# A change to a kernel

A Trainium2 kernel in raw Bass. Each change is traced through the code before it is run; then its result is given, and at the end why.

## The inputs

The reference program's inputs, by name, type and shape:

~~~text
x: float32 [6250, 512]
src: int32 [100000]
dst: int32 [100000]
L0_gnn_W_self1: float32 [512, 512]
L0_gnn_W_neigh1: float32 [512, 512]
L0_gnn_b1: float32 [512]
L0_gnn_W_self2: float32 [512, 512]
L0_gnn_W_neigh2: float32 [512, 512]
L0_gnn_b2: float32 [512]
L0_ffn_Wg: float32 [512, 8]
L0_ffn_W1: float32 [8, 512, 512]
L0_ffn_b1: float32 [8, 512]
L0_ffn_W2: float32 [8, 512, 512]
L0_ffn_b2: float32 [8, 512]
L0_ffn_gamma: float32 [8, 512]
L0_ffn_beta: float32 [8, 512]
~~~

## The kernel

This version passes the check below. Parts that the changes do not touch are left out, as marked.

~~~python
from contextlib import ExitStack
import numpy as np
import concourse.bass as bass
from concourse import mybir
F32 = mybir.dt.float32
F32R = mybir.dt.float32r
F16 = mybir.dt.float16
BF16 = mybir.dt.bfloat16
I32 = mybir.dt.int32
U32 = mybir.dt.uint32
ALU = mybir.AluOpType
ACT = mybir.ActivationFunctionType
AX = mybir.AxisListType
P = 128
N, D, E = 6250, 512, 100000
NE = 8
KC = D // P
# ... lines 18 to 39 left out
LN_ROWS = 4
LN_CH = -(-N // (P * LN_ROWS))
LN_BUF = 4
LN_IN = 5
LN_LEFT = N - (LN_CH - 1) * P * LN_ROWS
assert 0 < LN_LEFT <= P
# ... lines 46 to 56 left out
NB = NE * KC
def start_of(g):
    return min(g * P, LAST)
def build(nc, x, src, dst, w_self1, w_neigh1, b1, w_self2, w_neigh2, b2, Wg, W1, eb1, W2, eb2, gamma, beta, out):
    xn_d = nc.dram_tensor("xn_scratch", (N, 2 * D), F16, kind="Internal").ap()
    h1_d = nc.dram_tensor("h1_scratch", (N, 2 * D), F16, kind="Internal").ap()
    xn2_d = nc.dram_tensor("xn2_scratch", (N, D), F32, kind="Internal").ap()
    gate_d = nc.dram_tensor("gate_scratch", (N, NE), F32, kind="Internal").ap()
    wsplit_d = nc.dram_tensor("expert_weights_scratch", (NB, P, 2, 2, D), F32, kind="Internal").ap()
    with ExitStack() as ctx:
# ... lines 67 to 112 left out
        b1T = sb("b1T", [P, NE, KC])
        b1_rows = sb("b1_rows", [NB, P])
        wts_all = sb("wts", [P, 4, 2, KC, D], F32R)
        wts = [wts_all[:, 2 * i:2 * i + 2] for i in range(2)]
        wts_e = wts_all[:].rearrange("p a h k n -> p (a h k n)").rearrange(
            "p (r k h m n) -> p r k h m n", r=2, k=KC, h=2, m=2)
        store_all = sb("store_all", [P, 32, D])
        rows, w_raw = store_all[:, 0:SLOTS].bitcast(F16), store_all[:, 24:32].rearrange("p (m k) n -> p m k n", m=2)
        raw_blocks = store_all[:, SLOTS:SLOTS + 2]
        bias_all = sb("bias", [2, 2, D], F32R)
        bias = [bias_all[:, i, :] for i in range(2)]
        wg_s = sb("wg_s", [P, KC, NE])
# ... lines 125 to 127 left out
        with ExitStack() as c1:
            ln_in = [store_all[:, i * LN_ROWS:(i + 1) * LN_ROWS] for i in range(LN_IN)]
            ln_out = [store_all[:, LN_IN * LN_ROWS:(LN_IN + 1) * LN_ROWS].bitcast(F16) if i < 1 else
                      sbc(c1, f"ln_out{i}", [P, LN_ROWS, 2 * D], F16)[:] for i in range(LN_BUF)]
# ... lines 132 to 158 left out
            bias_raw = sbc(c1, "bias_raw", [2, 2, D])
            bias_t = ln_out[1][0:2, 0:2, :].bitcast(F32)
# ... lines 161 to 181 left out
        with ExitStack() as c2:
# ... lines 183 to 185 left out
            pair = of_experts[:, 0:D].bitcast(F16)
            agg_s = of_experts[:, 2 * D:3 * D]
            self_t = of_experts[:, D:2 * D].bitcast(F16)
            aT = sbc(c2, "aT", [P, 2, KC, P], F32R)
            sT = sbc(c2, "sT", [P, 2, KC, P], F32R)
            x2_t = sbc(c2, "x2_t", [P, D])
            h_t = x2_t
            x_t, xn2_t = w_raw[:, 1, 0], w_raw[:, 1, 1]
            w_both = sbc(c2, "w_both", [P, 2, 2, D], F32R)
# ... lines 195 to 200 left out
            xT = w_raw[:, 1, 2].rearrange("p (k n) -> p k n", k=KC)
# ... lines 202 to 227 left out
        with ExitStack() as c3:
            m_x2, m_y2 = store_all[:, 13:15], store_all[:, 15:17]
            m_h, m_yb, m_n, m_ng = (store_all[:, i] for i in range(4))
            m_hr = store_all[:, 6].rearrange("p (k n) -> p k n", k=KC)
            gbb = store_all[:, 7:13].rearrange("p (r i) d -> p r i d", r=2)
            m_xT = sbc(c3, "m_xT", [P, 2, KC, P], F32R)
            m_hT = sbc(c3, "m_hT", [P, 2, KC, P], F32R)
# ... lines 235 to 272 left out
        s_ln_in = [sem(f"s_ln_in{i}") for i in range(LN_IN)]
# ... lines 274 to 278 left out
        s_ln_n = sem("s_ln_n")
        s_ln_out = sem("s_ln_out")
        s_bound = sem("s_bound")
        s_boundP = sem("s_boundP")
        s_xn = [sem(f"s_xn{i}") for i in range(LN_BUF)]
# ... lines 284 to 305 left out
        names = ("iota sel selx arr slot seg segx node rdeg0 rdeg evac aggT aggHi aggLo self selfT selfHi "
                 "selfLo selfUsed dense relu res store xt bst mv std rstd nmr xn2 xT xTc logit lg mx ix e01 mask both pref "
# ... lines 308 to 324 left out
        EXPERT = 16 * (2 * KC + 3)
# ... lines 326 to 341 left out
        def weights_lo(dve, n, par):
            for m in range(2):
                dve.wait_ge(s_whi, n * 2 + m + 1)
                dve.tensor_tensor(wts[par][:, m, 1], w_raw[:, m], wts[par][:, m, 0].bitcast(F32),
                                  ALU.subtract).then_inc(s_wlo, 1)
        def ln_part(t, c):
            return t[:, :] if c < LN_CH - 1 else t[0:LN_LEFT, 0:1]
        def ln_rows(c):
            return range(LN_ROWS if c < LN_CH - 1 else 1)
        def all_xn(eng):
            for i in range(LN_BUF):
                eng.wait_ge(s_xn[i], 16 * (len(range(i, LN_CH, LN_BUF)) + (i == (LN_CH - 1) % LN_BUF)))
        def biases(dve):
            dve.wait_ge(s_brow, 32)
            dve.wait_ge(s_xn[1], 16 * len(range(1, LN_CH, LN_BUF)))
# ... lines 357 to 371 left out
        def layer(eng, l, hooks, step=None, ahead=0, opening=None, tail=None, loop_end=None, early=None, drain=None):
# ... lines 373 to 378 left out
            def tile(g, p, more={}):
# ... lines 380 to 388 left out
                for k in range(ST + 1):
                    for f, d in hooks.get(k, []):
# ... lines 391 to 430 left out
            for g in range(NT, NT + max(d for fs in hooks.values() for _, d in fs)):
                for k in sorted(hooks):
                    for f, d in hooks[k]:
# ... lines 434 to 442 left out
        def own_rows(n):
            return (slice(DUP, DUP + EVEN), slice(DUP + EVEN, P)) if isinstance(n, int) and n == NT - 1 else \
                (slice(0, P),)
# ... lines 446 to 448 left out
        def _(sp):
            def chunk_of(t, c):
                r0 = c * P * LN_ROWS
                return t[r0:r0 + P * LN_ROWS, :].rearrange("(p j) d -> p j d", p=P) if c < LN_CH - 1 else \
                    t[r0:N, :].rearrange("(p j) d -> p j d", j=1)
            def parts(c):
                return (slice(0, P),) if c < LN_CH - 1 else (slice(0, EVEN), slice(EVEN, LN_LEFT))
            def load_chunk(c):
                for r in parts(c):
                    sp.dma_start(ln_part(ln_in[c % LN_IN], c)[r], chunk_of(x, c)[r]).then_inc(s_ln_in[c % LN_IN], 16)
            def store_chunk(c):
                sp.wait_ge(s_ln_out, c + 1)
                for r in parts(c):
                    sp.dma_start(chunk_of(xn_d, c)[r], ln_part(ln_out[c % LN_BUF], c)[r]).then_inc(s_xn[c % LN_BUF], 16)
# ... lines 463 to 467 left out
            for c in range(LN_IN):
# ... lines 469 to 472 left out
            for c in range(LN_CH):
                store_chunk(c)
                if c + LN_IN < LN_CH:
                    load_chunk(c + LN_IN)
                if c == 2:
                    load_set(0, w_neigh1, w_self1)
                    for i, b in enumerate((b1, b2)):
                        sp.dma_start(bias_raw[:, i], brow(b).to_broadcast([2, D])).then_inc(s_brow, 16)
            load_set(1, w_neigh2, w_self2)
            def load_expert(e, par, landed=None):
                for k in range(KC):
                    for h in range(2):
                        sp.dma_start(wts_e[:, par, k, h].bitcast(F32), wsplit_d[e * KC + k, :, h] if isinstance(e, int) else
                                     wsplit_d[bass.ds(e * KC + k, 1), :, h].rearrange("a p m n -> (a p) m n")) \
# ... lines 487 to 489 left out
            def load_rows_of(e, par):
                at = (lambda t: t[e:e + 1]) if isinstance(e, int) else (lambda t: t[bass.ds(e, 1)])
                for i, d in enumerate((eb2, gamma, beta)):
                    sp.dma_start(gbb[:, par, i], at(d).to_broadcast([P, D])).then_inc(s_expert[par], 16)
# ... lines 494 to 526 left out
            sp.wait_ge(L[1]["dense"], NT)
            load_expert(1, 1)
            sp.wait_ge(s_expert[0], EXPERT)
            sp.sem_inc(s_wset, 1)
            sp.wait_ge(s_gate, GATED)
            sp.dma_start(gate_d[0:LAST + DUP, :].rearrange("(n p) e -> p n e", p=P), gm[:, 0:NT - 1, :]) \
                .then_inc(s_gate_st, 16)
            for r in own_rows(NT - 1):
                sp.dma_start(rows_at(gate_d, NT - 1)[r], gm[r, NT - 1, :]).then_inc(s_gate_st, 16)
            sp.wait_ge(s_expert[1], EXPERT)
            sp.sem_inc(s_wset, 1)
            sp.wait_ge(s_cnt, CNT_DONE)
            with sp.Fori(1, NE // 2) as e2:
                for par in range(2):
                    e = e2 * 2 + par
                    q = value(sp, tab_tiles[0:1, bass.ds(within(e - 1, NE), 1)], YT - 1)
                    alone(sp, M["y"], q + 1)
                    alone(sp, M["out"], q + 1)
                    load_expert(e, par, e2 * EXPERT)
                    load_rows_of(e, par)
                    alone(sp, s_expert[par], e2 * EXPERT + EXPERT)
                    sp.sem_inc(s_wset, 1)
        @block.gpsimd
        def _(pool):
            k = [0]
            def did(ins, wait=False):
                k[0] += 1
                ins.then_inc(s_const, 1)
                if wait:
                    pool.wait_ge(s_const, k[0])
            did(pool.memset(ed_i[:, 1, EB - 1, :], int(FAR)))
            did(pool.memset(ed_i[:, 0, EB - 1, :], 0))
            did(pool.iota(iota_i[:], pattern=[[1, P]], base=0, channel_multiplier=0))
            did(pool.iota(thr_i[:], pattern=[[P, NT]], base=0, channel_multiplier=0))
            did(pool.iota(tid_i[:], pattern=[[EP, EB]], base=0, channel_multiplier=1))
            did(pool.iota(rseli[:], pattern=[[1, 2]], base=0, channel_multiplier=1))
            did(pool.memset(eps_col[:], EPS))
            did(pool.memset(zero2[:].bitcast(F32), 0.0))
            did(pool.memset(one2[:].bitcast(F32), 1.0))
            did(pool.memset(up_col[:], UP))
            did(pool.memset(eps_up[:], EPS / (UP * UP)))
            did(pool.memset(onesq, 1.0))
            did(pool.memset(ident[:], 0.0), wait=True)
            did(pool.affine_select(out=ident[:], in_=ident[:], compare_op=ALU.not_equal, fill=1.0, base=0,
                                   pattern=[[-1, P]], channel_multiplier=1))
            did(pool.memset(upper[:], 1.0), wait=True)
            did(pool.affine_select(out=upper[:], in_=upper[:], compare_op=ALU.is_ge, fill=0.0, base=-1,
                                   pattern=[[1, P]], channel_multiplier=-1))
            did(pool.memset(srcT[:, ET:ETP], 0))
            did(pool.memset(dstT[:, ET:ETP], FAR))
            did(pool.memset(zero_row[:].bitcast(F32), 0.0))
            did(pool.iota(rank_i[:], pattern=[[0, NE], [P, TE]], base=0, channel_multiplier=1))
            did(pool.iota(col_i[:], pattern=[[P, COLS]], base=0, channel_multiplier=0))
            did(pool.iota(part_i[:], pattern=[[0, 1]], base=0, channel_multiplier=1))
            did(pool.iota(ecol_i[:], pattern=[[0, NE], [1, NE]], base=0, channel_multiplier=0))
            did(pool.iota(erow_i[:], pattern=[[1, NE], [0, NE]], base=0, channel_multiplier=0))
            assert k[0] == CONST
            pool.wait_ge(s_tab, TAB_DONE)
            all_xn(pool)
            for l, rows_d in ((0, xn_d), (1, h1_d)):
                S = L[l]
                if l == 1:
                    pool.iota(ebase_i[:], pattern=[[REGION, NE]], base=0, channel_multiplier=0).then_inc(s_const, 1)
                    pool.iota(tq_i[:], pattern=[[1, TQ]], base=0, channel_multiplier=0).then_inc(s_const, 1)
                    pool.wait_ge(L[0]["store"], STORED)
                for t in range(TT):
                    if l == 0 and t == 24:
                        pool.wait_ge(s_wset, 2)
                    if t >= SLOTS and t % BATCH == 0:
                        pool.wait_ge(S["slot"], t - SLOTS + BATCH)
                    elif t >= FLY - BATCH and t % BATCH == 0:
                        pool.wait_ge(S["arr"], t - FLY + BATCH)
                    pool.indirect_dma_start(
                        rows[:, t % SLOTS, :], None, rows_d,
                        bass.IndirectOffsetOnAxis(ap=srcT[:, t:t + 1], axis=0)).then_inc(s_rows[t % FLY], 16)
            def column(q):
                return lstq[:, q + AHEAD:q + AHEAD + 1] if isinstance(q, int) else lstq[:, bass.ds(q + AHEAD, 1)]
            def next_rows(q, half, landed):
                if landed is not None:
                    alone(pool, M["x"][half], landed)
                pool.tensor_copy(idx_x[:, half:half + 1], column(q)).then_inc(M["idx"], 1)
            def next_gates(q, half, landed):
                if landed is not None:
                    alone(pool, M["g"][half], landed)
                pool.tensor_copy(idx_g[:, half:half + 1], column(q)).then_inc(M["idxg"], 1)
            def next_places(q, half):
                pool.tensor_copy(idx_s[:, half:half + 1], column(q)).then_inc(M["idxs"], 1)
            def gather_x(q, half):
                if not (isinstance(q, int) and q < 2):
                    alone(pool, M["xT"], q - 1)
                alone(pool, M["idx"], q + 1)
                pool.indirect_dma_start(m_x2[:, half], None, xn2_d,
                                        bass.IndirectOffsetOnAxis(ap=idx_x[:, half:half + 1], axis=0)) \
                    .then_inc(M["x"][half], 16)
            def gather_gates(q, half):
                if not (isinstance(q, int) and q < 2):
                    alone(pool, M["gs"], q - 1)
                alone(pool, M["idxg"], q + 1)
                pool.indirect_dma_start(m_g[:, half * NE:(half + 1) * NE], None, gate_d,
                                        bass.IndirectOffsetOnAxis(ap=idx_g[:, half:half + 1], axis=0)) \
                    .then_inc(M["g"][half], 16)
            def scatter(q, half):
                if not (isinstance(q, int) and q == 0):
                    alone(pool, M["scat"], 16 * q)
                alone(pool, M["idxs"], q + 1)
                alone(pool, M["out"], q + 2)
                pool.indirect_dma_start(out, bass.IndirectOffsetOnAxis(ap=idx_s[:, half:half + 1], axis=0), m_y2[:, half], None,
                                        compute_op=ALU.add).then_inc(M["scat"], 16)
            def tile_m(q, half, pair):
                gather_x(q + 3, 1 - half)
                gather_gates(q, half)
                next_rows(q + 4, half, pair * 16 + 32)
                if not isinstance(q, int) or q >= 2:
# ... lines 640 to 682 left out
        def _(act):
# ... lines 684 to 700 left out
            def ln_norm(c):
                act.wait_ge(s_ln_b, c + 1)
                if c >= LN_BUF:
                    act.wait_ge(s_xn[c % LN_BUF], 16 * (c // LN_BUF))
                pn = slice(0, P if c < LN_CH - 1 else LN_LEFT)
                for j in ln_rows(c):
                    xj = ln_in[c % LN_IN][pn, j, :]
                    for to in (ln_out[c % LN_BUF][pn, j, 0:D], xj):
                        i = act.activation(to, xj, ACT.Identity,
                                           bias=ln_b[c % 2][pn, j:j + 1], scale=ln_r[c % 2][pn, j:j + 1])
                i.then_inc(s_ln_n, 1)
            ln_sqrt(0)
            for c in range(LN_CH):
                if c + 1 < LN_CH:
# ... lines 715 to 720 left out
            for l in range(2):
# ... lines 722 to 785 left out
                def agg_hi(n, p):
                    act.wait_ge(S["aggT"], n + 1)
                    act.wait_ge(S["dense"], n)
                    act.activation(aT[:, 0].rearrange("p k n -> p (k n)"), aT_p, ACT.Copy).then_inc(S["aggHi"], 1)
                def relu(n, p):
                    act.wait_ge(S["dense"], n + 1)
                    act.wait_ge(S["store"], n * 16)
                    act.activation(pair[:, 0:D], dense_p[p], ACT.Relu, scale=sc2[:, 0:1])
# ... lines 794 to 827 left out
                hooks = {1: [(evac, 1)], 2: [(store_res, 2)], 7: [(agg_hi, 1)], 15: [(self_hi, 0)], 16: [(load_self, -1)]}
                if l == 0:
                    hooks[17] = [(relu, 1)]
                else:
                    hooks.update({4: [(sqrt2, 2)], 6: [(norm2, 2)], 8: [(store_norm, 2)], 10: [(xT_copy, 2)], 3: [(load_x, 1)]})
                layer(act, l, hooks, early={4: [load_raw], 11: [expert_hi], 14: [store_split]} if l == 0 else None,
# ... lines 834 to 842 left out
            def h_relu(q, e):
                act.wait_ge(M["hT"], q + 1)
                act.wait_ge(M["hLo"], q)
                for k in range(KC):
# ... lines 847 to 894 left out
        def _(dve):
# ... lines 896 to 900 left out
                    dve.wait_ge(s_constv, kv[0])
            dve.wait_ge(s_const, CONST)
            didv(dve.tensor_copy(iota[:], iota_i[:]))
            didv(dve.tensor_copy(tid[:], tid_i[:]))
            didv(dve.tensor_copy(upper_r[:], upper[:]))
            didv(dve.tensor_copy(rsel[:, 0:1], rseli[:, 0:1]))
            didv(dve.tensor_scalar(rsel[:, 1:2], rseli[:, 1:2], -2.0, 3.0, ALU.mult, ALU.add))
            didv(dve.tensor_copy(thr_lo[:], thr_i[:]))
            didv(dve.tensor_copy(thr[:], thr_i[:]), wait=True)
            didv(dve.memset(thr[:, NT - 1:NT], float(LAST)), wait=True)
            didv(dve.tensor_scalar(thr_hi[:], thr_lo[:], float(P), None, ALU.add))
            didv(dve.tensor_copy(start_col[:, 0:NT], thr[:]))
            didv(dve.tensor_copy(start_col[:, NT:NT + 1], thr[:, 0:1]))
            didv(dve.memset(top2[:], 0.0))
            didv(dve.tensor_copy(rank0[:], rank_i[:]))
            didv(dve.tensor_copy(iota_c[:], col_i[:]))
            didv(dve.tensor_copy(part[:], part_i[:]))
            didv(dve.tensor_copy(ecol[:], ecol_i[:]))
            didv(dve.tensor_copy(erow[:], erow_i[:]))
            didv(dve.memset(nobody[:], 0.0), wait=True)
            didv(dve.tensor_tensor(tri[:], erow[:], ecol[:], ALU.is_ge))
            didv(dve.tensor_scalar(nobody[:, NT - 1:NT], part[:], float(DUP), float(P), ALU.is_lt, ALU.mult))
            didv(dve.tensor_scalar(idcode[:], thr[:], part[:, 0:1], -float(MID), ALU.add, ALU.add), wait=True)
            didv(dve.scalar_tensor_tensor(out=idcode[:, NT - 1:NT], in0=nobody[:, NT - 1:NT], scalar=0.0,
                                          in1=idcode[:, NT - 1:NT], op0=ALU.is_equal, op1=ALU.mult))
            didv(dve.memset(lstq[:], 0))
            didv(dve.tensor_copy(id_two[:], idcode[:, 0:2].unsqueeze(2).to_broadcast([P, 2, 2])))
            didv(dve.tensor_scalar(down[0][:], ident[:], 1.0 / UP, None, ALU.mult))
            didv(dve.memset(validq[:, 0:AHEAD], 0.0), wait=True)
            assert kv[0] == CONSTV
            kt = [0]
            def t(ins, wait=True):
                kt[0] += 1
                ins.then_inc(s_tab, 1)
                if wait:
                    dve.wait_ge(s_tab, kt[0])
            def ln_stats(c):
                dve.wait_ge(s_ln_in[c % LN_IN], 16 * (c // LN_IN + 1 + (c == LN_CH - 1)))
                pn = slice(0, P if c < LN_CH - 1 else LN_LEFT)
                for j in ln_rows(c):
                    i = dve.bn_stats(ln_bst[c % 2][pn, j, :], ln_in[c % LN_IN][pn, j, :])
                i.then_inc(s_ln_st, 1)
                dve.wait_ge(s_ln_st, c + 1)
                if c >= 2:
                    dve.wait_ge(s_ln_n, c - 1)
                for j in ln_rows(c):
                    i = dve.bn_aggr(ln_mv[c % 2][pn, j, :], ln_bst[c % 2][pn, j, :])
                i.then_inc(s_ln_mv, 1)
            def ln_scale(c):
                dve.wait_ge(s_ln_std, c + 1)
                if c >= 2:
                    dve.wait_ge(s_ln_n, c - 1)
                std, r, b = (ln_part(t[c % 2], c) for t in (ln_std, ln_r, ln_b))
                dve.reciprocal(r, std).then_inc(s_ln_r, 1)
                dve.wait_ge(s_ln_r, c + 1)
                dve.scalar_tensor_tensor(out=b, in0=ln_part(ln_mv[c % 2], c)[:, :, 0], scalar=-1.0,
                                         in1=r, op0=ALU.mult, op1=ALU.mult).then_inc(s_ln_b, 1)
            def ln_low(c):
                dve.wait_ge(s_ln_n, c + 1)
                pn = slice(0, P if c < LN_CH - 1 else LN_LEFT)
                for j in ln_rows(c):
                    half = ln_out[c % LN_BUF][pn, j, :]
                    i = dve.tensor_tensor(half[:, D:2 * D], ln_in[c % LN_IN][pn, j, :], half[:, 0:D], ALU.subtract)
                i.then_inc(s_ln_out, 1)
            kb = [0]
            def bstep(ins):
                kb[0] += 1
                ins.then_inc(s_bound, 1)
                dve.wait_ge(s_bound, kb[0])
            def bounds():
                dve.wait_ge(s_raw, 32)
                dve.wait_ge(s_brow, 32)
                weights = w_raw[:].rearrange("p m k n -> p (m k n)")
                dve.tensor_reduce(out=w_max[:], in_=weights, axis=AX.X, op=ALU.max)
                dve.tensor_reduce(out=w_min[:], in_=weights, axis=AX.X, op=ALU.min)
                dve.tensor_reduce(out=b_max[:], in_=bias_raw[:, 0], axis=AX.X, op=ALU.max)
                bstep(dve.tensor_reduce(out=b_min[:], in_=bias_raw[:, 0], axis=AX.X, op=ALU.min))
                dve.scalar_tensor_tensor(out=w_abs[:], in0=w_min[:], scalar=-1.0, in1=w_max[:], op0=ALU.mult, op1=ALU.max)
                bstep(dve.scalar_tensor_tensor(out=b_abs[:], in0=b_min[:], scalar=-1.0, in1=b_max[:], op0=ALU.mult,
                                               op1=ALU.max))
                bstep(dve.tensor_scalar(w_abs[:], w_abs[:], float(2 * D), None, ALU.mult))
                bstep(dve.tensor_tensor(w_abs[0:2, :], w_abs[0:2, :], b_abs[:], ALU.max))
                dve.tensor_scalar(b_wide, onesq, w_abs[:, 0:1], 2.0, ALU.mult, ALU.mult).then_inc(s_bound, 1)
                kb[0] += 1
            def scales():
                dve.wait_ge(s_boundP, 1)
                bstep(dve.tensor_reduce(out=bound[:], in_=bound_p, axis=AX.X, op=ALU.max))
                bstep(dve.tensor_scalar(bound[:], bound[:], 1e-25, 1e25, ALU.max, ALU.min))
                bstep(dve.tensor_scalar(bound_e[:], bound[:].bitcast(I32), EXPONENT, None, ALU.bitwise_and))
                bstep(dve.tensor_scalar(inv2[:], bound_e[:].bitcast(F32), 2.0 ** -14, None, ALU.mult))
                bstep(dve.reciprocal(sc2[:], inv2[:]))
                bstep(dve.tensor_scalar(sc2[:], sc2[:], 1.0 + 2.0 ** -7, None, ALU.mult))
                bstep(dve.tensor_scalar(sc2_e[:], sc2[:].bitcast(I32), EXPONENT, None, ALU.bitwise_and))
                dve.tensor_copy(sc2[:], sc2_e[:].bitcast(F32))
                dve.tensor_scalar(re2[:], inv2[:], UP, None, ALU.mult)
                bstep(dve.tensor_scalar(down[1][:], ident[:], inv2[:, 0:1], None, ALU.mult))
            def tables():
                dve.wait_ge(s_edges, 128)
                t(dve.tensor_copy(ed_f[:, 0], ed_i[:, 0]), wait=False)
                t(dve.tensor_copy(ed_f[:, 1], ed_i[:, 1]))
                t(dve.tensor_reduce(out=t_max[:], in_=ed_f[:, 1], axis=AX.X, op=ALU.max), wait=False)
                t(dve.tensor_reduce(out=t_min[:], in_=ed_f[:, 1], axis=AX.X, op=ALU.min))
                over_g = lambda a: a.unsqueeze(1).to_broadcast([EP, NT, EB])
                over_b = lambda a: a[0:EP, :].unsqueeze(2).to_broadcast([EP, NT, EB])
                t(dve.tensor_tensor(cmp_m[:], over_g(t_max[:]), over_b(thr_lo[:]), ALU.is_lt))
                t(dve.scalar_tensor_tensor(out=cmp_v[:], in0=cmp_m[:], scalar=float(ET), in1=over_g(tid[:]),
                                           op0=ALU.mult, op1=ALU.max))
                t(dve.tensor_reduce(out=first_c[:], in_=cmp_v[:], axis=AX.X, op=ALU.min))
                t(dve.tensor_tensor(cmp_m[:], over_g(t_min[:]), over_b(thr_hi[:]), ALU.is_lt))
                t(dve.tensor_tensor(cmp_v[:], cmp_m[:], over_g(tid[:]), ALU.mult))
                t(dve.tensor_tensor(cmp_v[:], cmp_v[:], cmp_m[:], ALU.add))
                t(dve.tensor_reduce(out=end_c[:], in_=cmp_v[:], axis=AX.X, op=ALU.max))
            def tables2():
                dve.wait_ge(s_tabT, 1)
                t(dve.tensor_reduce(out=first_g[:], in_=ps[0:NT, 4, 0:EP], axis=AX.X, op=ALU.min), wait=False)
                t(dve.tensor_reduce(out=end_g[:], in_=ps[0:NT, 4, P:P + EP], axis=AX.X, op=ALU.max))
                t(dve.tensor_tensor(span_g[:], end_g[:], first_g[:], ALU.subtract))
                t(dve.tensor_scalar(n_g2[:], span_g[:], -float(ST), 0.0, ALU.add, ALU.max))
                t(dve.tensor_scalar(f_wide[:], onesq[0:NT, 0:EP], first_g[:, 0:1], None, ALU.mult), wait=False)
                t(dve.tensor_scalar(n_wide[:], onesq[0:NT, 0:EP], n_g2[:, 0:1], None, ALU.mult))
                dve.wait_ge(s_tabT, 2)
                for j in range(2):
                    dstl = srcT if j == 0 else dstT
                    t(dve.tensor_copy(dstl[:, 0:4 * EP], ps[:, 2 * j, 0:4 * EP]), wait=False)
                    t(dve.tensor_copy(dstl[:, 4 * EP:ET], ps[:, 2 * j + 1, 0:3 * EP]), wait=False)
                dve.wait_ge(s_tabT, 3)
                t(dve.tensor_copy(tab_extra[:], ps[0:1, 5, 0:NT + 1]), wait=False)
                t(dve.tensor_copy(f_row[:], ps[0:1, 5, P:P + NT]), wait=False)
                t(dve.tensor_copy(n_row[:, 0:NT], ps[0:1, 5, 2 * P:2 * P + NT]))
                t(dve.scalar_tensor_tensor(out=tab_tile[:], in0=f_row[:], scalar=float(PACK), in1=n_row[:, 0:NT],
                                           op0=ALU.mult, op1=ALU.add), wait=False)
                over_b = lambda a: a.unsqueeze(2).to_broadcast([EP, NT, EB])
                tiles = tid[:].unsqueeze(1).to_broadcast([EP, NT, EB])
                b_first, b_extra, b_more = (ps[0:EP, 6, i * P:i * P + NT] for i in range(3))
                t(dve.tensor_tensor(ahead[:], tiles, over_b(b_first), ALU.subtract), wait=False)
                t(dve.scalar_tensor_tensor(out=base[:], in0=iota[0:EP, 0:NT], scalar=float(ST * PACK), in1=b_extra,
                                           op0=ALU.mult, op1=ALU.add))
                t(dve.tensor_scalar(in_win[:], ahead[:], 1.0, float(ST), ALU.add, ALU.min), wait=False)
                t(dve.tensor_scalar(in_more[:], ahead[:], float(1 - ST), 0.0, ALU.add, ALU.max))
                t(dve.tensor_tensor(in_more[:], in_more[:], over_b(b_more), ALU.min))
                t(dve.scalar_tensor_tensor(out=in_win[:], in0=in_win[:], scalar=float(PACK), in1=in_more[:],
                                           op0=ALU.mult, op1=ALU.add))
                t(dve.tensor_tensor(in_win[:], in_win[:], over_b(base[:]), ALU.add))
                t(dve.scalar_tensor_tensor(out=in_win[:], in0=ahead[:], scalar=0.0, in1=in_win[:],
                                           op0=ALU.is_ge, op1=ALU.mult))
                t(dve.tensor_reduce(out=need[:], in_=in_win[:].rearrange("p g b -> p b g"), axis=AX.X, op=ALU.max))
            def tables3():
                dve.wait_ge(s_tabT, 4)
                part1 = 4 * EP // BATCH
                t(dve.tensor_copy(tab_need[:, 0:part1],
                                  ps[0:1, 7, 0:4 * EP].rearrange("a (m b) -> a m b", b=BATCH)[:, :, BATCH - 1]), wait=False)
                t(dve.tensor_copy(tab_need[:, part1:], ps[0:1, 4, 0:3 * EP]
                                  .rearrange("a (m b) -> a m b", b=BATCH)[:, :, BATCH - 1]))
                assert kt[0] == TAB_DONE
            ln_stats(0)
            for c in range(LN_CH):
                if c + 1 < LN_CH:
                    ln_stats(c + 1)
                ln_scale(c)
                if c >= 1:
                    ln_low(c - 1)
                if c == 1:
                    tables()
                if c == 4:
                    tables2()
                if c == 7:
                    tables3()
                if c == 9:
                    bounds()
            ln_low(LN_CH - 1)
            weights_lo(dve, 0, 0)
            biases(dve)
            weights_ready(dve, 0)
            kp = [2 * SPARE]
            def pstep(ins):
                kp[0] += 1
                ins.then_inc(s_pick, 1)
                dve.wait_ge(s_pick, kp[0])
            dve.wait_ge(s_tab, TAB_DONE)
            dve.sem_inc(s_wl, 1)
            for l in range(2):
                S = L[l]
                all_xn(dve)
                if l == 0:
                    weights_lo(dve, 1, 1)
                    weights_ready(dve, 1)
                    scales()
                else:
                    dve.wait_ge(L[0]["store"], STORED)
                    dve.wait_ge(s_wst, 32 * NB + 1)
                    dve.wait_ge(s_const, CONST + 2)
                    dve.tensor_copy(ebase[:], ebase_i[:]).then_inc(s_constv, 1)
                    dve.tensor_copy(tq[:], tq_i[:]).then_inc(s_constv, 1)
                    dve.wait_ge(s_constv, CONSTV + 1)
                    dve.wait_ge(L[0]["rdeg"], NT)
                    dve.tensor_scalar(rdeg2[:], rdeg[:], re2[:, 0:1], None, ALU.mult).then_inc(s_rdeg2, 1)
                    dve.tensor_copy(run[:], ebase[:]).then_inc(s_constv, 1)
                    dve.wait_ge(s_constv, CONSTV + 3)
                def tile_iota(g, p):
                    dve.tensor_scalar(iota_g[:, p, :], iota[:], start_col[:, g:g + 1] if isinstance(g, int) else
                                      start_col[:, bass.ds(g, 1)], None, ALU.add).then_inc(S["iota"], 1)
                def next_iota(g, p):
                    dve.wait_ge(S["sel"], g * NSEL)
                    tile_iota(g + 1, 1 - p)
                def selections(k, g, p, x, t):
                    if k % SELW and k < ST:
                        return
                    if k == 0:
                        dve.wait_ge(S["iota"], g + 1)
                    w = min(SELW, ST - k) if k < ST else 1
                    if k == ST:
                        dve.wait_ge(S["segx"], x + 1)
                    elif k == 0 and not (isinstance(g, int) and g < 2):
                        dve.wait_ge(S["seg"], (g - 1) * ST + SEG0)
                    s = place_of(k, p)
                    dve.tensor_tensor(
                        sel[:, s:s + w, :], iota_g[:, p, :].unsqueeze(1).to_broadcast([P, w, P]),
                        dstT[:, bass.ds(t, w)].unsqueeze(2).to_broadcast([P, w, P]), ALU.is_equal) \
                        .then_inc(S["sel"] if k < ST else S["selx"], 1)
                def loop_end(x1):
                    alone(dve, S["selx"], x1)
                def degree(g, p):
                    dve.wait_ge(S["node"], g + 1)
                    dve.tensor_scalar(deg_m[:], deg_p[p][:, 0:1], UP, None, ALU.max).then_inc(S["rdeg0"], 1)
                def over_degree(g, p):
                    dve.wait_ge(S["rdeg0"], g + 1)
                    dve.reciprocal(rdeg[:, g:g + 1] if isinstance(g, int) else rdeg[:, bass.ds(g, 1)],
                                   deg_m[:]).then_inc(S["rdeg"], 1)
                def low_half(n, p):
                    dve.wait_ge(S["relu"], n + 1)
                    dve.tensor_tensor(pair[:, D:2 * D], h_t[:], pair[:, 0:D], ALU.subtract).then_inc(S["res"], 1)
                def self_lo(n, p):
                    dve.wait_ge(S["selfHi"], n + 1)
                    dve.tensor_tensor(sT[:, 1].rearrange("p k n -> p (k n)"), sT_p,
                                      sT[:, 0].rearrange("p k n -> p (k n)").bitcast(F32),
                                      ALU.subtract).then_inc(S["selfLo"], 1)
                def agg_lo(n, p):
                    dve.wait_ge(S["aggHi"], n + 1)
                    dve.tensor_tensor(aT[:, 1].rearrange("p k n -> p (k n)"), aT_p,
                                      aT[:, 0].rearrange("p k n -> p (k n)").bitcast(F32),
                                      ALU.subtract).then_inc(S["aggLo"], 1)
                def expert_lo(b, p):
                    dve.wait_ge(s_wh, b + 1)
                    dve.tensor_tensor(w_lo, raw_blocks, w_hi.bitcast(F32), ALU.subtract).then_inc(s_wl, 1)
                def residual(n, p):
                    dve.wait_ge(S["dense"], n + 1)
# ... lines 1147 to 1228 left out
                def column(n, p):
                    dve.wait_ge(S["place"], n * PLACE + 4)
                    dve.tensor_tensor(col_f[:], place[:], row_f[:], ALU.subtract).then_inc(S["place"], 1)
# ... lines 1232 to 1244 left out
                def gate_gap():
                    dve.wait_ge(S["e01"], NT)
                    dve.tensor_tensor(gap, top2[:, 1, :], top2[:, 0, :], ALU.subtract).then_inc(s_gate, 1)
# ... lines 1248 to 1261 left out
                hooks = {0: [(next_iota, 0)], 4: [(agg_lo, 1)], 14: [(self_lo, 0)]}
                if l == 0:
                    hooks[0] = [(degree, 1), (over_degree, 1), (next_iota, 0), (low_half, 2)]
                else:
                    hooks[0] = [(next_iota, 0), (moments, 2)]
                    hooks.update({3: [(scale, 2), (offset, 2)], 5: [(row_of, 3), (row_float, 3), (column, 3)],
# ... lines 1268 to 1270 left out
                    hooks[4] = [(places, 3), (positions, 3), (whole, 3), (agg_lo, 1)]
# ... lines 1272 to 1298 left out
                layer(dve, l, hooks, selections, ahead=1, loop_end=loop_end,
# ... lines 1300 to 1305 left out
            def x_lo(q):
                dve.wait_ge(M["xHi"], q + 1)
                dve.tensor_tensor(m_xT[:, 1].rearrange("p k n -> p (k n)"), mxT_p,
                                  m_xT[:, 0].rearrange("p k n -> p (k n)").bitcast(F32),
                                  ALU.subtract).then_inc(M["xLo"], 1)
# ... lines 1311 to 1314 left out
            cstep(dve.tensor_tensor(nrow[:], run[:], ebase[:], ALU.subtract))
# ... lines 1316 to 1319 left out
            pstep(dve.tensor_tensor(lst_0[:], lall[:, :, 1], lall[:, :, 0], ALU.subtract))
            pstep(dve.tensor_tensor(lst_0[:], lst_0[:], valid[:, :, 0], ALU.mult))
            pstep(dve.tensor_tensor(lall[:, :, 1], lst_0[:], lall[:, :, 0], ALU.add))
            def lists(es, out):
                pstep(dve.tensor_tensor(lst_d[:, es], lall[:, es, 1:TE + 1], lall[:, es, 0:TE], ALU.subtract))
# ... lines 1325 to 1340 left out
            pstep(lists(slice(1, NE), lst[:, 1:NE, :]))
# ... lines 1342 to 1353 left out
            def h_lo(q):
                dve.wait_ge(M["hHi"], q + 1)
                dve.tensor_tensor(m_hT[:, 1].rearrange("p k n -> p (k n)"), m_hr[:].rearrange("p k n -> p (k n)"),
                                  m_hT[:, 0].rearrange("p k n -> p (k n)").bitcast(F32),
                                  ALU.subtract).then_inc(M["hLo"], 1)
# ... lines 1359 to 1432 left out
        def _(pe):
# ... lines 1434 to 1468 left out
            for l in range(2):
# ... lines 1470 to 1475 left out
                def sums(k, g, p, x, t):
# ... lines 1477 to 1486 left out
                    pe.matmul(agg_p[p], sel[:, s, :], row[:, 0:D], start=k == 0, stop=False)
                    pe.matmul(agg_p[p], sel[:, s, :], row[:, D:2 * D], start=False, stop=False) \
# ... lines 1489 to 1493 left out
                def self_t_t(n, p):
# ... lines 1495 to 1498 left out
                    for k in range(KC):
                        for h in range(2):
                            i = pe.matmul(sT_p[:, k * P:(k + 1) * P], self_t[:, h * D + k * P:h * D + (k + 1) * P],
                                          down[l][:], start=h == 0, stop=h == 1)
                    i.then_inc(S["selfT"], 1)
                def agg_t(n, p):
                    pe.wait_ge(S["evac"], n + 1)
                    pe.wait_ge(S["aggLo"], n)
                    for k in range(KC):
                        i = pe.transpose(aT_p[:, k * P:(k + 1) * P], agg_s[:, k * P:(k + 1) * P], ident[:])
                    i.then_inc(S["aggT"], 1)
                def dense(k):
                    def step(n, p):
                        if k == 0:
                            if not (isinstance(n, int) and n < 2):
                                pe.wait_ge(S["res" if l else "relu"], n - 1)
                            elif l == 0:
                                pe.wait_ge(s_bound, SCALED)
                            pe.wait_ge(s_wset, l + 1)
                            pe.matmul(dense_p[p], one2[:], bias[l], start=True, stop=False)
                            pe.wait_ge(S["selfLo"], n + 1)
                        if k == KC:
                            pe.wait_ge(S["aggLo"], n + 1)
                        i = product(dense_p[p], wts[l][:, 1 - k // KC], sT if k < KC else aT, (k % KC,), k == 2 * KC - 1)
                        if k == KC - 1:
                            i.then_inc(S["selfUsed"], 1)
                        if k == 2 * KC - 1:
                            i.then_inc(S["dense"], 1)
                    return step
                def xT_t(n, p):
                    pe.wait_ge(S["xn2"], n + 1)
                    pe.wait_ge(S["xTc"], n)
                    pe.wait_ge(S["selfLo"], min(n + 2, NT) if isinstance(n, int) else n + 2)
                    for k in range(KC):
                        i = pe.transpose(xT_p[:, k * P:(k + 1) * P], xn2_t[:, k * P:(k + 1) * P], ident[:])
                    i.then_inc(S["xT"], 1)
                def logits(n, p):
                    pe.wait_ge(S["xTc"], n + 1)
                    pe.wait_ge(s_wg, 32)
                    pe.wait_ge(S["lg"], n)
                    pe.wait_ge(S["run"], n)
                    for k in range(KC):
                        i = pe.matmul(lg_p, xT[:, k, :], wg_s[:, k, :], start=k == 0, stop=k == KC - 1)
                    i.then_inc(S["logit"], 1)
                def prefix(n, p):
                    pe.wait_ge(S["both"], n + 1)
                    pe.wait_ge(S["run"], n)
                    if isinstance(n, int) and n < 2:
                        pe.wait_ge(s_pick, n * SPARE + 2)
                        if n:
                            pe.matmul(other_p, onesq, out_m[:, 0, :], start=True, stop=False)
                        pe.matmul(other_p, upper[:], out_m[:, n, :], start=n == 0, stop=True)
                    for c, ahead_of in ((0, upper_r), (NE, onesq_r)):
                        i = pe.matmul(pre_p[:, c:c + NE], ahead_of[:], out_s[:], start=True, stop=True)
                    i.then_inc(S["pref"], 1)
                def place_ids(n, p):
                    pe.wait_ge(S["oh"], 2 * n + 2)
                    for j in range(2):
                        i = pe.matmul(lst_p, oh_r[j], oh_c[j], start=isinstance(n, int) and n == 0 and j == 0,
                                      stop=isinstance(n, int) and n == NT - 1 and j == 1)
                    i.then_inc(S["listed"], 1)
                    if isinstance(n, int) and n < 2:
                        pe.wait_ge(s_pick, (n + 1) * SPARE)
                        for e in range(NE):
                            i = pe.matmul(spare_p[:, e, :], out_oh[:, e, :], id_two[:, n, :], start=False, stop=False)
                        i.then_inc(s_tabT, 1)
                if l == 1:
                    pe.wait_ge(s_constv, CONSTV + 3)
                    pe.wait_ge(L[0]["rdeg0"], NT)
                    pe.wait_ge(s_b1P, 2)
                    pe.wait_ge(s_bound, SCALED)
                hooks = {2 * k: [(dense(k), 1)] for k in range(2 * KC)}
                hooks[3] = [(agg_t, 1)]
                hooks[12].insert(0, (self_t_t, 0))
                if l == 1:
                    hooks.update({7: [(xT_t, 2)], 11: [(logits, 2)], 16: [(place_ids, 3)]})
                    hooks[2].append((prefix, 3))
                def drain(z):
                    p = z % 2
                    dense(0)(z, p)
                    agg_t(z, p)
                    prefix(z - 2, p)
                    for k in range(1, 2 * KC):
                        dense(k)(z, p)
                    xT_t(z - 1, 1 - p)
                    place_ids(z - 2, p)
                    logits(z - 1, 1 - p)
                    prefix(z - 1, 1 - p)
                    xT_t(z, p)
                    logits(z, p)
                    place_ids(z - 1, 1 - p)
                    prefix(z, p)
                    place_ids(z, p)
                layer(pe, l, hooks, sums, opening=opening, tail=closing, drain=drain if l else None)
            def x_t_m(q, half, landed):
                pe.wait_ge(M["x"][half], landed)
                pe.wait_ge(M["xLo"], q)
                for k in range(KC):
                    i = pe.transpose(mxT_p[:, k * P:(k + 1) * P], m_x2[:, half, k * P:(k + 1) * P], ident[:])
                i.then_inc(M["xT"], 1)
            def mm1(q, w):
                pe.wait_ge(M["hc"], q)
                pe.wait_ge(M["xLo"], q + 1)
                product(mh_p, w(0), m_xT, range(KC), True, start=True).then_inc(M["h"], 1)
            def h_t_m(q):
                pe.wait_ge(M["hc"], q + 1)
                pe.wait_ge(M["hr"], q)
                for k in range(KC):
                    i = pe.transpose(mhT_p[:, k * P:(k + 1) * P], m_h[:, k * P:(k + 1) * P], ident[:])
                i.then_inc(M["hT"], 1)
            def mm2(q, w):
                pe.wait_ge(M["yb"], q)
                pe.wait_ge(M["hLo"], q + 1)
                product(my_p, w(1), m_hT, range(KC), True, start=True).then_inc(M["y"], 1)
            def weights_of(e):
                return lambda m: wts_e[:, bass.ds(e % 2, 1), :, :, m, :].rearrange("p r k h n -> p (r h) k n")
            def experts_of(q):
                cell = tab_use[0:1, q:q + 1] if isinstance(q, int) else tab_use[0:1, bass.ds(q, 1)]
                packed = value(pe, cell, (PACK + 1) * NE)
                return within(packed // PACK, NE), within(packed % PACK, NE - 1)
            pe.sem_inc(M["y"], 1)
            x_t_m(0, 0, 16)
            def tile_m(q, half, pair):
                e, e_before = (0, 0) if isinstance(q, int) and q < LEAST else experts_of(q)
                if not isinstance(q, int) or q >= 1:
                    h_t_m(q - 1)
                pe.wait_ge(s_wset, e + 3)
                mm1(q, weights_of(e))
                x_t_m(q + 1, 1 - half, pair * 16 + (16 + half * 16))
                if not isinstance(q, int) or q >= 1:
# ... lines 1629 to 1642 left out
def kernel(**inputs):
# ... lines 1644 to 1651 left out
    args.append(nc.dram_tensor("out_0", (N, D), F32, kind="ExternalOutput").ap())
# ... lines 1653 to 1655 left out
~~~

## The check

Each version is built for the chip and then run in the instruction-level simulator with its race detector on. The run must end, and the outputs must be finite and agree with the reference within bounds. A version can fail by a data race, a semaphore race, a deadlock, NaN or inf, wrong values, a read of memory that it has not written, or a refusal by the build. The simulator fills memory that was never written with NaN and refuses most reads of bytes that still belong to an earlier tile.

## Change 1, to the kernel above

~~~diff
--- before.py
+++ after.py
@@ -1567,8 +1567,8 @@
                     pe.wait_ge(L[0]["rdeg0"], NT)
                     pe.wait_ge(s_b1P, 2)
                     pe.wait_ge(s_bound, SCALED)
-                hooks = {2 * k: [(dense(k), 1)] for k in range(2 * KC)}
-                hooks[3] = [(agg_t, 1)]
+                hooks = {2 * k + 2 * (k // KC): [(dense(k), 1)] for k in range(2 * KC)}
+                hooks[5] = [(agg_t, 1)]
                 hooks[12].insert(0, (self_t_t, 0))
                 if l == 1:
                     hooks.update({7: [(xT_t, 2)], 11: [(logits, 2)], 16: [(place_ids, 3)]})
~~~

### Trace

1. One hunk, in the PE's hook table, with KC = 512 // 128 = 4.
- `dense(k)` keys go from 0,2,4,6,8,10,12,14 to `2*k + 2*(k//4)` = 0,2,4,6,10,12,14,16.
- `agg_t` moves from key 3 to key 5.
- It touches `dense_p`, `aT_p`, `aT`, `sT`, `sT_p`, `lst_p` and the semaphores `dense`, `selfUsed`, `aggT`, `aggLo`, `selfT`.

2. The table after the unchanged lines. `hooks[12].insert(0, (self_t_t, 0))` still finds key 12, which now holds dense(5), so no KeyError arises. For l = 0 the table is 0: d0, 2: d1, 4: d2, 5: agg_t, 6: d3, 10: d4, 12: self_t_t then d5, 14: d6, 16: d7. Whether key 16 is visited depends on `range(ST + 1)`. ST is left out, but the unchanged layer-1 table uses PE key 16 for `place_ids`.

3. For l = 1, `hooks.update({7: ..., 11: ..., 16: [(place_ids, 3)]})` runs next. Before the change key 16 was free. Now it holds `[(dense(7), 1)]`, and `update` replaces that list outright. `hooks[2].append((prefix, 3))` is unaffected. In layer 1's tile loop dense(7) is therefore never issued.

4. What goes with dense(7): the `product(...)` call for `aT` chunk 3 with last flag `k == 2 * KC - 1`, and `if k == 2 * KC - 1: i.then_inc(S["dense"], 1)`. No other printed line increments `S["dense"]`. The only remaining call in layer 1 is in `drain(z)`: `for k in range(1, 2 * KC): dense(k)(z, p)`. The lines calling `drain` are left out. Its body handles the tail tiles z-2, z-1 and z, with one dense chain for tile z.

5. Layer 1 by hand, with `L[1]["dense"]` starting at 0.
- n = 0: `agg_hi` waits on `aggT >= 1` and `dense >= 0`, and passes. `agg_lo(0)` brings `aggLo` to 1. PE runs d0 to d6 of tile 0, and `dense` stays 0.
- DVE `residual(0)` has `dve.wait_ge(S["dense"], n + 1)` and needs 1. It blocks where it is hooked; those lines are left out.
- n = 1: `agg_t(1)` waits on `evac >= 2` and `aggLo >= 1`, at best bringing `aggT` to 2. ACT `agg_hi(1)` has `act.wait_ge(S["dense"], n)` and needs 1, so it blocks.
- `aggHi` stays at 1, so `agg_lo(1)`, waiting on `aggHi >= 2`, blocks and `aggLo` stays at 1.
- PE dense(4) for n = 1 has `pe.wait_ge(S["aggLo"], n + 1)` and needs 2, so PE stops here if not earlier.

6. Can `drain` rescue the count? It is issued on the same PE stream, for the tail tile. N = 6250 rows in tiles of 128 give about 49 tiles. PE cannot pass dense(4) of tile 1, so it reaches neither a middle tile nor the drain. The cycle is PE on `aggLo`, DVE on `aggHi`, ACT on `dense`, and `dense` on a PE instruction that is absent. SP's `sp.wait_ge(L[1]["dense"], NT)` could not be met either.

7. Does something fail earlier, in layer 0? d7(n) now sits at key 16 of tile n+1.
- `relu(n)` at ACT key 17 waits on `dense >= n+1`, which key 16 supplies.
- `agg_hi(n)` at ACT key 7 needs `dense >= n`, supplied one tile earlier at key 16. That wait still covers all `aT` reads d4 to d7 of tile n-1, because the increment rides on the last matmul. The Trainium skill, "TensorE: Matmul & The Clock Gate", states that matmuls finish in program order.
- `agg_t(n)` at key 5 waits on `evac >= n+1` (ACT key 1) and `aggLo >= n`, which guard `agg_s` and `aT_p` as before.
- d4 at key 10 waits on `aggLo >= n+1`, which follows from agg_t at key 5 through ACT key 7 and DVE key 4. All PE inputs to that chain precede key 10.
- `selfUsed` stays at key 6, before `self_t_t` at key 12. `self_t_t`'s own waits and `self_hi` are left out.
- In the tail loop, `for k in sorted(hooks)` includes key 16, so the last tile's d7 is reached and `dense` ends at NT.

The printed lines show no layer-0 fault.

8. Does layer 1 produce a race or NaN before it stalls? `dense_p[p]` lacks its last term, but its readers wait on `dense` and never read it. The group for tile 0 stays open in `dense_p[0]`, while tile 1 opens `dense_p[1]` with `start=True`. Reusing `dense_p[0]` needs dense(0) of n = 2, which waits on `res >= 1` and lies past the stall. A builder check on unclosed groups is not among the printed lines.

9. Weighing. The overwritten key 16 removes the loop's only increment of `L[1]["dense"]`, and steps 5 and 6 give a wait cycle on every schedule by tile 1 of layer 1. A layer-0 race from the shifted keys remains only a possibility in lines left out. The missing product term never reaches an output. The run is expected to stop in a deadlock.

Verdict before the run: it deadlocks (chance of passing: 2 in 100).

### Result

The version deadlocked.

~~~text
DeadlockException: Deadlock detected!
simulate(): machine quiescent with 5 timeline(s) still parked — deadlock:
  Core 0: PE waits for ACT, ACT waits for DVE, DVE waits for PE.
  The program has branches, so an instruction said to be still to come may never run.
  Core 0: PE is stuck at I-18113 (EventSemaphore, just before kernel.py:1533): s2_xn2 (Sem192) is 0 and must be >= 1. ACT I-7729 (Activation, kernel.py:807) would add 1, but comes 7 instructions after I-7717, where ACT is stuck; 8 more instructions would add to it.
  Core 0: ACT is stuck at I-7717 (EventSemaphore, just before kernel.py:753): s2_res (Sem184) is 0 and must be >= 1. DVE I-10765 (TensorScalarPtr, kernel.py:1150) would add 1, but comes 2 instructions after I-10763, where DVE is stuck; 8 more instructions would add to it.
  Core 0: DVE is stuck at I-10763 (EventSemaphore, just before kernel.py:1150): s2_dense (Sem183) is 0 and must be >= 1. PE I-21228 (Matmult, kernel.py:1462) would add 1, but comes 1095 instructions after I-18113, where PE is stuck.
  Core 0: SP is stuck at I-21885 (FusedRegOps, just after kernel.py:333): s2_seg (Sem171) is 42 and must be >= 44. PE I-18135 (Matmult, kernel.py:1488) would add 1, but comes 8 instructions after I-18113, where PE is stuck; 111 more instructions would add to it.
  Core 0: PL is stuck at I-4238 (RegisterMove, just before kernel.py:599): s2_slot (Sem170) is 36 and must be >= 40. SP I-795 (EventSemaphore, just after kernel.py:333) adds 4 on each pass of its loop, and SP is stuck in that loop at I-21885; 13 more instructions would add to it.
~~~

## Trying a fix

Steps 3 to 5 found this: `hooks.update` replaces key 16, leaving the drain's increment 1095 instructions beyond PE. `s2_dense` stays 0 for DVE, `s2_res` for ACT, `s2_xn2` for PE, which stops before step 5's dense(4). Key 16 must hold dense(7), then `place_ids`, as before.

~~~diff
--- before.py
+++ after.py
@@ -1572,5 +1572,6 @@
                 hooks[12].insert(0, (self_t_t, 0))
                 if l == 1:
-                    hooks.update({7: [(xT_t, 2)], 11: [(logits, 2)], 16: [(place_ids, 3)]})
+                    hooks.update({7: [(xT_t, 2)], 11: [(logits, 2)]})
+                    hooks[16].append((place_ids, 3))
                     hooks[2].append((prefix, 3))
                 def drain(z):
~~~

The append leaves dense(7) on key 16, so every tile again increments `S["dense"]`, and `place_ids` still follows it. Keys 7 and 11 are free in the new table, so nothing else is lost. The remaining risk is a left-out DVE hook, likely `residual`, that now waits for a product two keys later, or a buffer ordering in layer 1 that the stall hid. Layer 0 already ran with the shifted keys, which makes a pass likely. Chance of passing: 86 in 100.

The patched version passed the check.

The pass confirms the cause. The patch cures the fault: `dense(7)` stays on key 16 with `place_ids` behind it, and every shifted key of the change is kept. The words "as before" in the text before the run are wrong of key 16 itself: in the kernel above `dense(7)` stood on key 14 and key 16 held `place_ids` alone, so only the order of the two is as before. The forecast's `residual` risk was a guess at left-out hooks, and no deadlock came of it. The two changed lines ran only together, so neither is proven alone, and the patched version was not run on a chip.

## Why change 1 failed

The deciding rule comes from the code: `update` on a dict overwrites the list of an existing key, while `append` and `insert` add to it. In the kernel above the keys `2 * k` end at 14, so key 16 was free and the same `update` line did no harm.

A chip would hang too (not run): the code leaves the wait unmet, and the Trainium skill, "Debugging Trainium Hangs", names unsatisfiable semaphore waits as a cause of hangs.

The trace in hindsight. The forecast was right. Step 3 decided it, and step 4 confirmed the lost increment.

Step 6 is false in "The cycle is PE on `aggLo`, DVE on `aggHi`, ACT on `dense`". The message shows PE on `s2_xn2`, ACT on `s2_res` and DVE on `s2_dense`. Step 5 named the DVE stop in `residual(0)` but did not test `xT_t(0)` at key 7, which comes before `dense(4)` of tile 1 at key 10. Step 5 is also wrong to have ACT block in `agg_hi(1)` and DVE block in `agg_lo(1)`.

Steps 2, 4, 5 and 7 rested on left-out lines (ST, the `drain` call, the hook of `residual`, the waits of `self_t_t`). The failing run reached layer 1 without a reported layer-0 race, and the build accepted the open group of step 8. The patched version then passed with the shifted keys in both layers, which bears out step 7.

To carry over. When a change renumbers the keys of a hook table, list the new keys and test them against every later `update` of that table and every later assignment to one of its keys, for each layer. A collision with either silently drops the steps on that key that the new list does not repeat, together with any semaphore increment that they carry.
